# A change to a kernel

A Trainium2 kernel in raw Bass. Each change is traced through the code before it is run; then its result is given, and at the end why.

## The inputs

From the reference program:

~~~python
kernel_name = 'mk_conv_attn_hybrid_d4_conv_nchw128_r4_ca248a'
~~~

The reference program's inputs, by name, type and shape:

~~~text
x: float32 [16, 32, 16, 16]
L0_conv_A: float32 [16, 16]
L0_conv_Bm: float32 [16, 64]
L0_conv_Cm: float32 [64, 16]
L0_conv_D: float32 [64]
L0_conv_W_in: float32 [64, 32]
L0_conv_b_in: float32 [64]
L0_conv_W_out: float32 [32, 64]
L0_conv_b_out: float32 [32]
L0_conv_gamma: float32 [32]
L0_conv_beta: float32 [32]
L1_conv_w1: float32 [16, 32]
L1_conv_b1: float32 [16]
L1_conv_a1: float32 []
L1_conv_w2: float32 [16, 32]
L1_conv_b2: float32 [16]
L1_conv_a2: float32 []
L1_conv_wa: float32 [32, 32]
L1_conv_ba: float32 [32]
L1_conv_aa: float32 []
L2_attn_wq: float32 [32, 32]
L2_attn_wk: float32 [32, 32]
L2_attn_wv: float32 [32, 32]
L2_attn_wo: float32 [32, 32]
L2_attn_lora_A_q: float32 [8, 32]
L2_attn_lora_B_q: float32 [32, 8]
L2_attn_lora_A_k: float32 [8, 32]
L2_attn_lora_B_k: float32 [32, 8]
L2_attn_lora_A_v: float32 [8, 32]
L2_attn_lora_B_v: float32 [32, 8]
L2_ffn_W: float32 [32, 32]
L2_ffn_V: float32 [32, 32]
L2_ffn_gamma: float32 [32]
L2_ffn_beta: float32 [32]
L3_attn_fwd_in_proj: float32 [32, 164]
L3_attn_fwd_conv_w: float32 [96, 4]
L3_attn_fwd_conv_b: float32 [96]
L3_attn_fwd_A_log: float32 [4]
L3_attn_fwd_dt_bias: float32 [4]
L3_attn_fwd_D: float32 [4]
L3_attn_fwd_norm_w: float32 [64]
L3_attn_fwd_out_proj: float32 [64, 32]
L3_attn_bwd_in_proj: float32 [32, 164]
L3_attn_bwd_conv_w: float32 [96, 4]
L3_attn_bwd_conv_b: float32 [96]
L3_attn_bwd_A_log: float32 [4]
L3_attn_bwd_dt_bias: float32 [4]
L3_attn_bwd_D: float32 [4]
L3_attn_bwd_norm_w: float32 [64]
L3_attn_bwd_out_proj: float32 [64, 32]
L3_ffn_ffn_w1: float32 [33, 19, 32, 128]
L3_ffn_ffn_b1: float32 [33, 19, 128]
L3_ffn_ffn_w2: float32 [33, 19, 128, 32]
L3_ffn_ffn_b2: float32 [33, 19, 32]
L3_ffn_wq: float32 [33, 19, 32, 32]
L3_ffn_wk: float32 [33, 19, 32, 32]
L3_ffn_wv: float32 [33, 19, 32, 32]
L3_ffn_wo: float32 [33, 19, 32, 32]
L3_ffn_attn_mask: bool [33, 19]
L3_ffn_ffn_mask: bool [33, 19]
~~~

## The kernel

This version passes the check below. Parts that the changes do not touch are left out, as marked.

~~~python
from contextlib import ExitStack
import numpy as np
import concourse.bass as bass
from concourse import mybir
ALU = mybir.AluOpType
ACT = mybir.ActivationFunctionType
F32 = mybir.dt.float32
BF16 = mybir.dt.bfloat16
U32 = mybir.dt.uint32
I32 = mybir.dt.int32
AX = mybir.AxisListType.X
P = 128
B, C, T = 16, 32, 256
G = P // C
J = B // G
N = J * T
HALF = N // 2
TT = T // P
HEADS = 4
HD = C // HEADS
E2 = 2 * C
NS = 16
PH = E2 // HEADS
K = 4
NB, NOPS, HID = 33, 19, 128
ARENA = 29696
STATES = B * (T + 1)
BANKS = 8
STEP_BANK = HALF // B
assert BANKS * STEP_BANK == T
UNITS = 3 * B
STEPS = (4, 3, 3)
assert np.prod(STEPS) >= NB
EPS = 1e-5
MASKED = -1e30
ROWS = 2 * G * HEADS
WEIGHTS = [
    ("ident", P), ("centre", P), ("avg_by_group", G), ("block", P), ("eps", 1), ("one", 1),
    ("L0_W_in", P), ("L0_BmT", P), ("L0_AT", P), ("L0_Cm", P), ("L0_W_outT", P),
    ("L0_D", 1), ("L0_b_in", 1), ("L0_W_inT", E2), ("L0_beta", 1), ("L0_gamma", 1), ("L0_b_out", 1),
    ("L1_w1T", P), ("L1_w2T", P), ("L1_waT", P),
    ("L1_b1", 1), ("L1_b2", 1), ("L1_ba", 1), ("L1_a1", 1), ("L1_a2", 1), ("L1_aa", 1),
    ("neg_ident", P), ("ones32", C), ("group_mask", G),
    ("L2_wqT", P), ("L2_wkT", P), ("L2_wvT", P),
    ("L2_A_q", P), ("L2_A_k", P), ("L2_A_v", P), ("L2_B_qT", P), ("L2_B_kT", P), ("L2_B_vT", P),
    ("cos", T), ("sin", T), ("head_mask", G * HEADS), ("L2_wo_by_head", C),
    ("F_WT", P), ("F_VT", P), ("F_gamma", 1), ("F_beta", 1), ("avg_g", P),
    ("M_dtW", 2 * ROWS), ("M_dt_bias", 1), ("M_A_log", 1), ("M_sign", 1),
    ("key_rows", G), ("query_ones", G), ("query_rows", HEADS), ("key_minus_ones", HEADS), ("avg_e", 2 * C),
]
for _d in ("fwd", "bwd"):
    WEIGHTS += [(f"{_d}_proj", E2 + 2 * NS), (f"{_d}_taps", E2 + 2 * NS), (f"{_d}_z", 2 * P), (f"{_d}_bx", 1),
                (f"{_d}_bB", 1), (f"{_d}_bC", 1), (f"{_d}_D", 1), (f"{_d}_norm", 1), (f"{_d}_out", 2 * C)]
COL = {}
NW = 0
for _n, _w in WEIGHTS:
    COL[_n] = (NW, _w)
    NW += _w
CONSTS = [("identb", P), ("zeros", P), ("mask_above", P), ("mask_below", P), ("zeros2", P)]
CCOL = {}
NC = 0
for _n, _w in CONSTS:
    CCOL[_n] = (NC, _w)
    NC += _w
def hybrid_block(nc, x, weights, consts, w1, b1, w2, b2, wq, wk, wv, wo, attn_mask, ffn_mask, out):
    with ExitStack() as ctx:
        def sb(name, shape, dt=F32):
            return ctx.enter_context(nc.sbuf_tensor(name, shape, dt))
        class Signals(dict):
            def __missing__(self, what):
                self[what] = ctx.enter_context(nc.semaphore("s_" + what.replace(" ", "_")))
                return self[what]
        s = Signals()
        class Chain:
            def __init__(self, eng, sem):
                self.eng, self.sem, self.n = eng, sem, 0
            def __call__(self, ins):
                self.n += 1
                ins.then_inc(self.sem, 1)
                self.eng.wait_ge(self.sem, self.n)
        ps = ctx.enter_context(nc.psum_tensor("ps", [P, 8, HALF], F32))
        wsb = sb("wsb", [P, NW])
        csb = sb("csb", [P, NC], BF16)
        def W(name, rows=P):
            at, w = COL[name]
            return wsb[0:rows, at:at + w]
        def CB(name, rows=P):
            at, w = CCOL[name]
            return csb[0:rows, at:at + w]
        def CB_pair(first, second):
            assert CCOL[first][0] + CCOL[first][1] == CCOL[second][0]
            return csb[:, CCOL[first][0]:CCOL[second][0] + CCOL[second][1]]
        def banks(a, b):
            return ps[:, a:b, :].rearrange("p a b -> p (a b)")
        X = sb("X", [P, N])
        xc = sb("xc", [P, N])
        sq = sb("sq", [P, N])
        sigma = sb("sigma", [P, J * TT * G])
        xn = sb("xn", [P, N])
        u_w = sb("u_w", [P, P])
        g1 = sb("g1", [P, P])
        g2 = sb("g2", [P, P])
        d_wout = sb("d_wout", [E2, P])
        z_b = sb("z_b", [E2, 1])
        u_b = sb("u_b", [P, 1])
        o_b = sb("o_b", [P, 1])
        bn6 = sb("bn6", [P, J, 6])
        mv = sb("mv", [P, J, 2])
        rstd = sb("rstd", [P, J])
        prob = sb("prob", [P, 2, 3 * HALF])
        prob6 = prob[:].rearrange("p a (b c) -> p (a b) c", c=HALF)
        oat = sb("oat", [P, N])
        lora = sb("lora", [P, 3, P])
        den = sb("den", [P, N])
        vt = sb("vt", [P, J * TT, P])
        arena = sb("arena", [P, ARENA])
        states = arena[:, ARENA - STATES:].rearrange("p (g j t) -> p g j t", g=G, j=J)
        class Arena:
            def __init__(self):
                self.at = 0
            def __call__(self, *dims):
                n = int(np.prod(dims))
                v = arena[:, self.at:self.at + n]
                self.at += n
                assert self.at <= ARENA - STATES
                names = " ".join("abcd"[:len(dims)])
                if len(dims) == 1:
                    return v
                return v.rearrange(f"p ({names}) -> p {names}", **dict(zip("abcd", dims)))
        at = Arena()
        pr = at(3, N)
        pm = at(3, N)
        e2z = at(G, J, T)
        by_query1 = at(3, HALF)
        softmax1 = at(3, 4, TT)
        at = Arena()
        wqkv = sb("wqkv", [P, 3, P])
        wrot = sb("wrot", [P, 2, P])
        qk = at(2, N)
        qrs = at(N)
        kz = at(G * HEADS, J, T)
        by_query = at(3, HALF)
        softmax = at(3, 4, HEADS)
        nm = sb("nm", [P, 2, P], BF16)
        fst = sb("fst", [P, 8])
        at = Arena()
        xs = at(J, G, T + K - 1)
        wx = at(2, E2)
        wbc = at(2, 2, C)
        wout = at(2, 2 * C)
        xf = at(J, 2 * T)
        xdt = at(J * TT, G, HEADS, 2 * PH)
        bp = at(N)
        cp = at(N)
        bz = at(G, J, T)
        drow = bz.rearrange("p a b c -> p a (b c)")
        dtt = at(J * TT, 2 * ROWS)
        zf = at(J, 2 * T)
        yg = at(J, 2 * T)
        decay = at(3, HALF)
        gram = at(3, HALF)
        cs = at(J, T + 1)
        c3 = sb("c3", [P, J, T + 1], BF16)
        by_token = sb("by_token", [P, HEADS * N], BF16)
        low = lambda t: t.bitcast(BF16).rearrange("p (a n) -> p a n", n=N)
        key_side = ((low(xc[:]), low(sq[:])), (low(den[:]), low(vt[:].rearrange("p a b -> p (a b)"))))
        prob_flat = prob[:].rearrange("p a b -> p (a b)")
        query_side = (by_token[:].rearrange("p (h n) -> p h n", h=HEADS), low(prob_flat[:, 0:2 * N]))
        projected = prob_flat[:, 2 * N:3 * N]
        xr = x.rearrange("(j g) c h w -> (g c) j (h w)", g=G)
        Xj = X[:].rearrange("p (j t) -> p j t", j=J)
        def halves(t):
            return [t[:, h * HALF:(h + 1) * HALF] for h in range(2)]
        def norm_tensor(pe, n):
            for h in range(2):
                pe.wait_ge(s["X ready"], n + 1)
                nc.tensor.matmul(ps[:, h, :], W("centre"), halves(X)[h], start=True, stop=True).then_inc(s["centred"], 1)
            for h in range(2):
                pe.wait_ge(s["squares"], 2 * n + h + 1)
                for jt in range(h * 4, h * 4 + 4):
                    mm = nc.tensor.matmul(ps[:, 6 + h, jt * G:(jt + 1) * G], sq[:, jt * P:(jt + 1) * P], W("avg_by_group"),
                                          start=True, stop=True)
                mm.then_inc(s["variance"], 1)
            for h in range(2):
                pe.wait_ge(s["1/sigma"], 2 * n + h + 1)
                for jt in range(h * 4, h * 4 + 4):
                    mm = nc.tensor.matmul(ps[:, 2 + h, (jt % 4) * P:(jt % 4 + 1) * P],
                                          sq[:, jt * P:(jt + 1) * P], W("ident"),
                                          start=True, stop=True)
                mm.then_inc(s["1/sigma rows"], 1)
        def norm_vector(dve, n):
            for h in range(2):
                dve.wait_ge(s["squares"], 2 * n + h + 1)
                nc.vector.tensor_copy(halves(xc)[h], ps[:, h, :]).then_inc(s["centred copy"], 1)
            for h in range(2):
                dve.wait_ge(s["sigma"], 2 * n + h + 1)
                cols = sigma[:, h * 4 * G:(h + 1) * 4 * G]
                nc.vector.reciprocal(cols, cols).then_inc(s["1/sigma by token"], 1)
                dve.wait_ge(s["1/sigma by token"], 2 * n + h + 1)
                nc.vector.tensor_copy(halves(sq)[h].rearrange("p (a c) -> p a c", c=C),
                                      cols.unsqueeze(2).to_broadcast([P, 4 * G, C])).then_inc(s["1/sigma"], 1)
            for h in range(2):
                dve.wait_ge(s["1/sigma rows"], 2 * n + h + 1)
                dve.wait_ge(s["centred copy"], 2 * n + h + 1)
                nc.vector.tensor_tensor(halves(xn)[h], halves(xc)[h], ps[:, 2 + h, :], ALU.mult).then_inc(s["normalised"], 1)
        def norm_scalar(act, n):
            act.preload_act_table(ACT.Sqrt)
            for h in range(2):
                act.wait_ge(s["centred"], 2 * n + h + 1)
                nc.scalar.activation(halves(sq)[h], ps[:, h, :], ACT.Square).then_inc(s["squares"], 1)
            for h in range(2):
                act.wait_ge(s["variance"], 2 * n + h + 1)
                cols = slice(h * 4 * G, (h + 1) * 4 * G)
                nc.scalar.activation(sigma[:, cols], ps[:, 6 + h, cols], ACT.Sqrt, bias=W("eps")).then_inc(s["sigma"], 1)
        xnj = xn[:].rearrange("p (j t) -> p j t", j=J)
        def bank_fill(n, k, g, rows, w_in):
            mm = nc.tensor.matmul(ps[0:rows, k, g * P:(g + 1) * P], w_in[:, C * g:C * g + rows],
                                  xnj[:, :, STEP_BANK * k:STEP_BANK * (k + 1)], start=(g == 0), stop=True, skip_group_check=True)
            if g == G - 1:
                mm.then_inc(s["bank filled"], 1)
        def bank_out(k, g, rows, w_out):
            mm = nc.tensor.matmul(ps[C * g:C * g + C, k, 0:P], w_out, states[0:rows, g, :, STEP_BANK * k + 1:STEP_BANK * (k + 1) + 1],
                                  start=True, stop=True)
            if g == G - 1:
                mm.then_inc(s["bank out"], 1)
        def step_columns(k, rows, t):
            return ps[0:rows, k, :].rearrange("p (b t) -> p b t", t=STEP_BANK)[:, :, t]
        def recur_tensor(pe, n, rows, w_in, w_state, w_out):
            for t in range(T):
                k, r = t // STEP_BANK, t % STEP_BANK
                if r == 0 and n == 0:
                    pe.wait_ge(s["bank biased"], k + 1)
                if t > 0:
                    pe.wait_ge(s["state"], n * T + t)
                nc.tensor.matmul(step_columns(k, rows, r), w_state, states[0:rows, :, :, t].rearrange("p g j -> p (g j)"),
                                 start=False, stop=True, skip_group_check=True).then_inc(s["pre-state"], 1)
                if k > 0 and r in (4, 7, 10, 13):
                    bank_out(k - 1, (r - 4) // 3, rows, w_out)
                if k < BANKS - 1 and r in (17, 20, 23, 26):
                    if n == 0 and k + 1 == 6 and r == 17:
                        pe.wait_ge(s["L0 skip added"], 2)
                    if n == 1 and STEP_BANK * (k + 1) == P and r == 17:
                        pe.wait_ge(s["F input"], 2)
                    bank_fill(n, k + 1, (r - 17) // 3, rows, w_in)
            pe.wait_ge(s["state"], (n + 1) * T)
            for g in range(G):
                bank_out(BANKS - 1, g, rows, w_out)
        def recur_scalar(act, n, rows, func):
            for t in range(T):
                act.wait_ge(s["pre-state"], n * T + t + 1)
                nc.scalar.activation(states[0:rows, :, :, t + 1].rearrange("p g j -> p (g j)"),
                                     step_columns(t // STEP_BANK, rows, t % STEP_BANK), func).then_inc(s["state"], 1)
        def add_bank_out(dve, n, k):
            dve.wait_ge(s["bank out"], BANKS * n + k + 1)
            cols = Xj[:, :, STEP_BANK * k:STEP_BANK * (k + 1)]
            return nc.vector.tensor_tensor(cols, cols, ps[:, k, 0:P].rearrange("p (j t) -> p j t", j=J), ALU.add)
        def gate(dve, link, d, j):
            dve.wait_ge(s["M products"], 3 * B * d + 12 * (j + 1))
            link(nc.vector.scalar_tensor_tensor(yg[:, j, :], xf[:, j, :], W(("fwd", "bwd")[d] + "_D"), ps[:, 6 + j % 2, :],
                                                ALU.mult, ALU.add))
            dve.wait_ge(s["M z"], 4 * (d + 1))
            nc.vector.tensor_tensor(yg[:, j, :], yg[:, j, :], zf[:, j, :], ALU.mult).then_inc(s["M y"], 1)
        def decay_part(link, d, part):
            rows, dst = cs[ROWS * d:ROWS * (d + 1), :, :], c3[ROWS * part:ROWS * (part + 1), :, :]
            link(nc.vector.tensor_copy(dst, rows))
            if part < 2:
                link(nc.vector.tensor_tensor(rows, rows, dst, ALU.subtract))
        def decay_operand(d, k):
            sums = c3[:, :, 1 - d:1 - d + T]
            if k < G:
                return nc.vector.tensor_scalar(key_side[d][k // 2][:, k % 2, :].rearrange("p (j t) -> p j t", j=J), sums,
                                               W("key_rows")[:, k:k + 1], W("query_ones")[:, k:k + 1], ALU.mult, ALU.add)
            h = k - G
            return nc.vector.tensor_scalar(query_side[d][:, h, :].rearrange("p (j t) -> p j t", j=J), sums,
                                           W("query_rows")[:, h:h + 1], W("key_minus_ones")[:, h:h + 1], ALU.mult, ALU.add)
        at = Arena()
        w1z = at(G, HID)
        w1s = at(HID)
        w4 = at(4, C)
        wbd = at(4, P)
        hidden = at(2 * G, HALF)
        rq = at(2, N)
        rkz = at(G, J, T)
        rmb = at(J * TT * G)
        w2s = at(C)
        b1s = at(1)
        b2s = at(1)
        h0 = sb("h0", [C, C])
        best = sb("best", [1, 8])
        op_at = sb("op_at", [1, 8], U32)
        masks = sb("masks", [1, 2, NB * NOPS], I32)
        flags = prob[0:1].rearrange("p a b -> p (a b)")[:, 0:(NB + 1) * NOPS].rearrange("p (n o) -> p n o", n=NB + 1)
        skipped = sb("skipped", [1, NOPS])
        acting = sb("acting", [1, (NB + 1) * NOPS], I32)
        rnm = nm[0:J * TT * G]
        def routed(name, eng, attention, feed_forward, pick=None):
            count = [eng.alloc_register(f"n_{what}") for what in ("pick", "attention", "ffn")]
            for r in count:
                eng.reg_mov(r, 0)
            op, at, use_a, use_f = (eng.alloc_register(r) for r in ("op", "block", "attention_mask", "ffn_mask"))
            eng.wait_ge(s["op picked"], 1)
            eng.reg_load(op, op_at[0:1, 0:1])
            eng.reg_load(at, acting[0:1, bass.ds(nc.s_assert_within(eng.snap(op), 0, NOPS - 1), 1)])
            def step():
                i = nc.s_assert_within(eng.snap(at), 0, NB - 1)
                o = nc.s_assert_within(eng.snap(op), 0, NOPS - 1)
                at_op = nc.s_assert_within(i * NOPS + o, 0, NB * NOPS - 1)
                eng.reg_load(use_a, masks[0:1, 0, bass.ds(at_op, 1)])
                eng.reg_load(use_f, masks[0:1, 1, bass.ds(at_op, 1)])
                with eng.If_ne(use_a, 0):
                    attention(i, o, eng.snap(count[1]))
                    eng.reg_add(count[1], count[1], 1)
                eng.reg_add(count[0], count[0], 1)
                with eng.If_ne(use_f, 0):
                    feed_forward(i, o, eng.snap(count[2]), eng.snap(count[0]))
                    eng.reg_add(count[2], count[2], 1)
                if pick is not None:
                    with eng.If_eq(use_f, 0):
                        pick(eng.snap(count[0]))
                eng.wait_ge(s["op picked"], eng.snap(count[0]) + 1)
                eng.sem_inc(s[name + " saw the pick"], 1)
                eng.reg_load(op, op_at[0:1, 0:1])
                after = nc.s_assert_within(eng.snap(at) * NOPS + NOPS + eng.snap(op), 0, (NB + 1) * NOPS - 1)
                eng.reg_load(at, acting[0:1, bass.ds(after, 1)])
            outer, middle, inner = STEPS
            with eng.Fori(0, outer), eng.If_lt(at, NB), eng.Fori(0, middle), eng.If_lt(at, NB), eng.Fori(0, inner), eng.If_lt(at, NB):
                step()
        M_BLOCKS = (((0, 0), (0, 1), (1, 1)), ((0, 0), (1, 0), (1, 1)))
        block = ctx.enter_context(nc.Block())
        @block.sync
        def _(sp):
            sp.dma_start(Xj, xr).then_inc(s["x loaded"], 16)
            l0 = COL["L1_w1T"][0]
            sp.dma_start(wsb[:, 0:l0], weights[:, 0:l0]).then_inc(s["L0 weights loaded"], 16)
            sp.dma_start(wsb[:, l0:], weights[:, l0:]).then_inc(s["weights loaded"], 16)
            sp.dma_start(csb[:], consts).then_inc(s["consts loaded"], 16)
            sp.dma_start(masks[:, 0, :], attn_mask.rearrange("(a n) o -> a (n o)", a=1)).then_inc(s["masks loaded"], 16)
            sp.dma_start(masks[:, 1, :], ffn_mask.rearrange("(a n) o -> a (n o)", a=1)).then_inc(s["masks loaded"], 16)
            sp.wait_ge(s["M weights"], 1)
            sp.wait_ge(s["normalised"], 8)
            for i in range(K):
                for g in range(G):
                    sp.dma_start(xs[C * i:C * i + C, :, g, K - 1 - i:K - 1 - i + T],
                                 xn[C * g:C * g + C, :].rearrange("p (j t) -> p j t", j=J)).then_inc(s["M stack"], 16)
            sp.wait_ge(s["normalised"], 10)
            def attention(i, op, n):
                for m, w in enumerate((wq, wk, wv, wo)):
                    sp.dma_start(w4[:, m, :], w[bass.ds(i, 1), bass.ds(op, 1), :, :].rearrange("a b c d -> (a b) c d")
                                 .to_broadcast([G, C, C])).then_inc(s["R attention weights"], 16)
            def feed_forward(i, op, n, step):
                at = (bass.ds(i, 1), bass.ds(op, 1))
                sp.dma_start(w1s, w1[at[0], at[1], :, :].rearrange("a b c d -> (a b) c d").to_broadcast([G, C, HID]))\
                    .then_inc(s["R first weights"], 16)
                sp.wait_ge(s["R ffn written"], n * 2)
                sp.dma_start(b1s, b1[at[0], at[1], :].rearrange("a b (c d) -> (a b c) d", d=1)).then_inc(s["R ffn weights"], 16)
                sp.dma_start(w2s, w2[at[0], at[1], :, :].rearrange("a b c d -> (a b c) d")).then_inc(s["R ffn weights"], 16)
                sp.dma_start(b2s, b2[at[0], at[1], :].rearrange("a b (c d) -> (a b) c d", d=1).to_broadcast([G, C, 1]))\
                    .then_inc(s["R ffn weights"], 16)
            routed("sync", sp, attention, feed_forward)
            sp.wait_ge(s["X ready"], 6)
            sp.dma_start(out.rearrange("(j g) c h w -> (g c) j (h w)", g=G), Xj).then_inc(s["stored"], 16)
            sp.wait_ge(s["stored"], 16)
        @block.tensor
        def _(pe):
            pe.wait_ge(s["L0 weights loaded"], 16)
            nc.tensor.matmul(ps[:, 4, 0:P], W("L0_W_in", E2), W("L0_BmT", E2), start=True, stop=True)
            nc.tensor.matmul(ps[:, 4, P:2 * P], W("L0_Cm", E2), W("L0_W_outT", E2), start=True, stop=True)
            nc.tensor.matmul(ps[0:E2, 5, 0:1], W("L0_W_inT", C), W("L0_beta", C), start=True, stop=True).then_inc(s["L0 folds"], 1)
            pe.wait_ge(s["L0 z bias"], 1)
            nc.tensor.matmul(ps[:, 4, 2 * P:3 * P], W("L0_W_in", E2), d_wout[:], start=True, stop=True)
            nc.tensor.matmul(ps[:, 5, 2:3], W("L0_BmT", E2), z_b[:], start=True, stop=True)
            nc.tensor.matmul(ps[:, 5, 1:2], d_wout[:], z_b[:], start=True, stop=True).then_inc(s["L0 folds"], 1)
            norm_tensor(pe, 0)
            pe.wait_ge(s["L0 weights"], 1)
            pe.wait_ge(s["normalised"], 2)
            for g in range(G):
                bank_fill(0, 0, g, NS, u_w[:])
            for h in range(2):
                nc.tensor.matmul(ps[:, 6 + h, :], g2[:], halves(xn)[h], start=True, stop=True).then_inc(s["L0 skip"], 1)
            recur_tensor(pe, 0, NS, u_w[:], W("L0_AT", NS)[:, 0:NS], g1[0:NS, 0:C])
            pe.wait_ge(s["weights loaded"], 16)
            for i, w in enumerate("qkv"):
                mm = nc.tensor.matmul(ps[:, 0, i * P:(i + 1) * P], W("L2_A_" + w, HD), W(f"L2_B_{w}T", HD), start=True, stop=True)
            mm.then_inc(s["lora products"], 1)
            pe.wait_ge(s["gn done"], 1)
            for i, w in enumerate(("L1_w2T", "L1_w1T", "L1_waT")):
                for h in range(2):
                    nc.tensor.matmul(ps[:, 2 * i + h, :], W(w), halves(xn)[h], start=True, stop=True).then_inc(s["L1 proj"], 1)
            queries = pm[:, 1, :].rearrange("p (j t) -> p j t", j=J)
            pe.wait_ge(s["L1 prelu"], 2)
            for b in range(B + 4):
                if b < B:
                    j, g = b // G, b % G
                    if b < G:
                        pe.wait_ge(s["L1 keys"], b + 1)
                    if b >= 3:
                        pe.wait_ge(s["L1 exp"], b - 2)
                    for qt in range(TT):
                        mm = nc.tensor.matmul(ps[:, b % 3, qt * T:(qt + 1) * T], queries[:, j, qt * P:(qt + 1) * P], e2z[:, g, j, :],
                                              start=True, stop=True)
                    mm.then_inc(s["L1 scores"], 1)
                if b == 1:
                    pe.wait_ge(s["L1 prelu"], 3)
                    for jt in range(J * TT):
                        mm = nc.tensor.matmul(ps[:, 6 + jt // 4, (jt % 4) * P:(jt % 4 + 1) * P], pm[:, 2, jt * P:(jt + 1) * P],
                                              W("ident"), is_transpose=True, start=True, stop=True)
                    mm.then_inc(s["values turned"], 1)
                if 2 <= b < B + 2:
                    v = b - 2
                    pe.wait_ge(s["L1 probabilities"], v + 1)
                    if v >= 3:
                        pe.wait_ge(s["L1 turned saved"], v - 2)
                    for i in range(4):
                        mm = nc.tensor.matmul(ps[:, 3 + v % 3, i * P:(i + 1) * P], by_query1[:, v % 3, i * P:(i + 1) * P],
                                              W("ident"), is_transpose=True, start=True, stop=True)
                    mm.then_inc(s["L1 turned"], 1)
                if b >= 7 and b % G == 3:
                    j = (b - 7) // G
                    pe.wait_ge(s["L1 turned saved"], G * (j + 1))
                    pe.wait_ge(s["values by token"], 1)
                    for qt in range(TT):
                        c0 = (j % 2) * T + qt * P
                        for kt in range(TT):
                            for g in range(G):
                                mm = nc.tensor.matmul(ps[C * g:C * g + C, 6 + j // 2, c0:c0 + P], vt[:, j * TT + kt, C * g:C * g + C],
                                                      prob6[:, (j * G + g) % 6, (qt * TT + kt) * P:(qt * TT + kt + 1) * P],
                                                      start=(kt == 0), stop=(kt == TT - 1))
                    mm.then_inc(s["L1 pv"], 1)
            norm_tensor(pe, 1)
            pe.wait_ge(s["L2 weights"], 1)
            pe.wait_ge(s["normalised"], 4)
            for i, w in enumerate((wqkv[:, 1, :], wrot[:, 1, :], wqkv[:, 0, :], wrot[:, 0, :])):
                for h in range(2):
                    mm = nc.tensor.matmul(ps[:, 2 * i + h, :], w, halves(xn)[h], start=True, stop=True)
                mm.then_inc(s["L2 proj"], 1)
            pe.wait_ge(s["L2 rotated"], 1)
            for jt in range(J * TT):
                mm = nc.tensor.matmul(ps[:, jt // 4, (jt % 4) * P:(jt % 4 + 1) * P], xn[:, jt * P:(jt + 1) * P], wqkv[:, 2, :],
                                      start=True, stop=True)
            mm.then_inc(s["L2 proj"], 1)
            pe.wait_ge(s["consts loaded"], 16)
            pe.wait_ge(s["L2 values by token"], 1)
            pe.wait_ge(s["L2 rotated"], 2)
            q = qk[:, 0, :].rearrange("p (j t) -> p j t", j=J)
            for u in range(UNITS + 5):
                if u < UNITS:
                    b, part = u // 3, u % 3
                    j, g = b // G, b % G
                    if b < G and part == 0:
                        pe.wait_ge(s["L2 keys"] if g % 2 else s["L2 keys scalar"], g // 2 + 1)
                    if u >= 3:
                        pe.wait_ge(s["L2 exp"], u - 2)
                    bank = ps[:, part, :]
                    if part == 0:
                        nc.tensor.matmul(bank, CB("identb"), CB("mask_above").unsqueeze(1).to_broadcast([P, HEADS, P]),
                                         start=True, stop=False)
                        for h in range(HEADS):
                            mm = nc.tensor.matmul(bank[:, h * P:(h + 1) * P], q[:, j, 0:P], kz[:, g * HEADS + h, j, 0:P],
                                                  start=False, stop=(h == HEADS - 1))
                    else:
                        for h in range(2):
                            nc.tensor.matmul(bank[:, h * T:(h + 1) * T], q[:, j, P:T],
                                                  kz[:, g * HEADS + 2 * (part - 1) + h, j, :], start=(h == 0), stop=False)
                        mm = nc.tensor.matmul(bank.rearrange("p (h k) -> p h k", h=2)[:, :, P:T], CB("identb"),
                                              CB("mask_above").unsqueeze(1).to_broadcast([P, 2, P]), start=False, stop=True)
                    mm.then_inc(s["L2 scores"], 1)
                if u >= 2 and u - 2 < UNITS:
                    v = u - 2
                    pe.wait_ge(s["L2 probabilities"], v + 1)
# ... lines 470 to 474 left out
                    mm.then_inc(s["L2 turned"], 1)
                if u >= 5 and (u - 5) % 3 == 0 and (u - 5) // 3 < B:
                    b = (u - 5) // 3
                    j, g = b // G, b % G
                    pe.wait_ge(s["L2 turned saved"], 3 * (b + 1))
                    if b >= 2:
                        pe.wait_ge(s["L2 added"], b - 1)
                    for qt, kt in ((0, 0), (1, 0), (1, 1)):
                        for h in range(HEADS):
# ... lines 484 to 487 left out
                    mm.then_inc(s["L2 pv"], 1)
                if u >= 7 and (u - 7) % 3 == 0:
                    b = (u - 7) // 3
                    pe.wait_ge(s["L2 attended"], b + 1)
# ... lines 492 to 498 left out
            nc.tensor.matmul(ps[:, 6, 0:2], W("avg_g"), fst[:, 0:2], start=True, stop=True).then_inc(s["F stats"], 1)
            pe.wait_ge(s["F input"], 1)
            for g in range(G):
                bank_fill(1, 0, g, C, W("ident"))
# ... lines 503 to 508 left out
            def project_x(d):
                off = (K - 1) * d
                for gp in range(2):
                    for h in range(2):
                        for gl in range(2):
                            mm = nc.tensor.matmul(ps[E2 * gl:E2 * (gl + 1), 2 * gp + h, :], wx[:, d, :],
                                                  xs[:, 2 * h:2 * h + 2, 2 * gp + gl, off:off + T], start=True, stop=True)
                        mm.then_inc(s["M x proj"], 1)
            def project_z(d):
                for gp in range(2):
                    for h in range(2):
                        nc.tensor.matmul(ps[:, 2 * gp + h, :], W(("fwd", "bwd")[d] + "_z")[:, gp * P:(gp + 1) * P], halves(xn)[h],
                                         start=True, stop=True).then_inc(s["M z proj"], 1)
            def project_out(d):
                pe.wait_ge(s["M squares"], J * (d + 1))
                for bank, lhs, rhs, done in ((4, W("avg_e"), zf, s["M mean squares"]), (6, wout[:, d, :], yg, s["M out"])):
                    for h in range(2):
                        for gp in range(2):
                            mm = nc.tensor.matmul(ps[2 * C * gp:2 * C * (gp + 1), bank + h, :], lhs,
                                                  rhs[:, 2 * h:2 * h + 2, gp * T:(gp + 1) * T], start=True, stop=True)
                        mm.then_inc(done, 1)
# ... lines 530 to 539 left out
            for d in range(2):
# ... lines 541 to 572 left out
                for n in range(3 * B + 2):
                    if n < 3 * B:
# ... lines 575 to 579 left out
                        if n % 3 == 0:
# ... lines 581 to 584 left out
                            for i, (sk, tq) in enumerate(blocks):
                                mm = nc.tensor.matmul(ps[:, 4 + b % 2, i * P:(i + 1) * P], bz[:, g, j, sk * P:(sk + 1) * P],
                                                      cpj[:, j, tq * P:(tq + 1) * P], start=(i == 0), stop=(i == 2))
                            mm.then_inc(s["M CB"], 1)
                        diag = st_ == tt_
                        if diag:
                            nc.tensor.matmul(ps[:, n % 4, :], CB("identb"),
                                             CB("mask_below" if d == 0 else "mask_above").unsqueeze(1).to_broadcast([P, HEADS, P]),
                                             start=True, stop=False)
                        keys, queries = j * T + st_ * P, j * T + tt_ * P
                        nc.tensor.matmul(ps[:, n % 4, :], key_side[d][g // 2][:, g % 2, keys:keys + P],
                                         query_side[d][:, :, queries:queries + P], start=not diag, stop=True)\
                            .then_inc(s["M exponent"], 1)
                    if n >= 2:
# ... lines 599 to 602 left out
                        last = m % 3 == (d if tt_ == 0 else 2)
                        if m % 12 == 0 and 4 * d + j >= 2:
                            pe.wait_ge(s["M y"], 4 * d + j - 1)
                        pe.wait_ge(s["M gram"], 3 * B * d + m + 1)
                        c0 = (g // 2) * T + tt_ * P
                        y = [ps[E2 * (g % 2) + C * pair:E2 * (g % 2) + C * (pair + 1), 6 + j % 2, c0:c0 + P] for pair in range(2)]
                        for i in range(2):
                            for pair in range(2):
                                h = 2 * pair + i
                                mm = nc.tensor.matmul(y[pair], xdt[:, j * TT + st_, g, h, :], gram[:, m % 3, h * P:(h + 1) * P],
                                                      start=(first and i == 0), stop=(last and i == 1))
                        mm.then_inc(s["M products"], 1)
            project_out(1)
            norm_tensor(pe, 4)
            def attention(i, op, n):
# ... lines 618 to 642 left out
                for b in range(B + 1):
                    if b < B:
# ... lines 645 to 647 left out
                        for kt in range(TT):
                            nc.tensor.matmul(ps[:, b % 4, kt * T:(kt + 1) * T], rkz[:, g, j, kt * P:(kt + 1) * P], q[:, j, :],
                                             start=(kt == 0), stop=False)
                            for qt in range(TT):
                                row = (j * TT + qt) * G + g
                                for part in range(2):
                                    c0 = kt * T + qt * P
                                    mm = nc.tensor.matmul(ps[:, b % 4, c0:c0 + P],
                                                          CB("identb", rows)[:, row:row + 1].to_broadcast([rows, P]),
                                                          rnm[:, part, :], start=False, stop=(kt == 1 and qt == 1 and part == 1))
                        mm.then_inc(s["R scores T"], 1)
                    if b >= 1:
# ... lines 660 to 693 left out
        def _(act):
# ... lines 695 to 724 left out
            def keys_scalar(g):
                for h in range(HEADS):
                    gh = g * HEADS + h
                    ins = nc.scalar.activation(kz[:, gh, :, :].rearrange("p j t -> p (j t)"), qk[:, 1, :], ACT.Copy,
                                               scale=W("head_mask")[:, gh:gh + 1])
                ins.then_inc(s["L2 keys scalar"], 1)
# ... lines 731 to 767 left out
            def gates(d):
                for k in range(4):
                    gp, h = k // 2, k % 2
                    act.wait_ge(s["M z proj"], 4 * d + k + 1)
                    nc.scalar.activation(zf[:, 2 * h:2 * h + 2, gp * T:(gp + 1) * T],
                                         ps[:, k, :].rearrange("p (j t) -> p j t", j=2), ACT.Silu).then_inc(s["M z"], 1)
            def sigmas(d):
                for h in range(2):
                    act.wait_ge(s["M mean squares"], 2 * d + h + 1)
                    nc.scalar.activation(halves(oat)[h], halves(oat)[h] if d == 0 else ps[:, 4 + h, :], ACT.Sqrt, bias=W("eps"))\
                        .then_inc(s["M sigma"], 1)
            def squares(d, j):
                act.wait_ge(s["M y"], J * d + j + 1)
                nc.scalar.activation(zf[:, j, :], yg[:, j, :], ACT.Square).then_inc(s["M squares"], 1)
            gates(0)
            for d in range(2):
# ... lines 784 to 806 left out
                for n in range(3 * B):
# ... lines 808 to 811 left out
                    nc.scalar.activation(decay[:, n % 3, :], ps[:, n % 4, :], ACT.Exp).then_inc(s["M decay"], 1)
                    if n % 12 == 6 and n > 12:
                        squares(d, n // 12 - 1)
                    if d == 1 and n == 2:
                        act.wait_ge(s["M mean squares saved"], 2)
                        sigmas(0)
                        act.preload_act_table(ACT.Exp)
                squares(d, J - 1)
                act.preload_act_table(ACT.Silu if d == 0 else ACT.Sqrt)
            act.wait_ge(s["M forward added"], 1)
            sigmas(1)
            norm_scalar(act, 4)
            def attention(i, op, n):
                for m, dst in enumerate((rq[:, 0, :], rq[:, 1, :], oat[:])):
                    act.wait_ge(s["R proj"], n * 3 + (m + 1))
                    nc.scalar.activation(dst, banks(2 * m, 2 * m + 2), ACT.Copy).then_inc(s["R copied"], 1)
                act.wait_ge(s["R values turned"], n + 1)
                nc.scalar.activation(vt[:].rearrange("p a b -> p (a b)"), banks(6, 8), ACT.Copy).then_inc(s["R values by token"], 1)
                for b in range(B):
                    act.wait_ge(s["R scores T"], n * B + (b + 1))
                    if b >= 2:
                        act.wait_ge(s["R pv"], n * B + (b - 1))
                    nc.scalar.activation(prob[:, b % 2, 0:HALF], ps[:, b % 4, :], ACT.Exp, scale=C ** -0.5).then_inc(s["R exp"], 1)
            def feed_forward(i, op, n, step):
                act.preload_act_table(ACT.Relu)
                act.wait_ge(s["R ffn weights"], n * 48 + 48)
                for k in range(0, 2 * G, 2):
                    act.wait_ge(s["R hidden"], n * 8 + (k + 1))
                    nc.scalar.activation(hidden[:, k, :], ps[:, k % 4, :], ACT.Relu, bias=b1s).then_inc(s["R relu scalar"], 1)
            routed("scalar", act, attention, feed_forward)
        @block.vector
        def _(dve):
            link = Chain(dve, s["vector step"])
            dve.wait_ge(s["x loaded"], 16)
            nc.vector.memset(states[:, :, :, 0:1], 0.0).then_inc(s["X ready"], 1)
            dve.wait_ge(s["L0 weights loaded"], 16)
            nc.vector.tensor_scalar(d_wout[:], W("L0_W_outT", E2), W("L0_D", E2), None, ALU.mult).then_inc(s["L0 d_wout"], 1)
            dve.wait_ge(s["L0 folds"], 1)
            nc.vector.tensor_tensor(z_b[:], W("L0_b_in", E2), ps[0:E2, 5, 0:1], ALU.add).then_inc(s["L0 d_wout"], 1)
            dve.wait_ge(s["L0 d_wout"], 2)
            nc.vector.scalar_tensor_tensor(u_w[:], ps[:, 4, 0:P], W("L0_gamma"), W("block"), ALU.mult, ALU.mult)
            nc.vector.tensor_tensor(g1[:], W("block"), ps[:, 4, P:2 * P], ALU.mult).then_inc(s["L0 z bias"], 1)
            dve.wait_ge(s["L0 folds"], 2)
            nc.vector.scalar_tensor_tensor(g2[:], ps[:, 4, 2 * P:3 * P], W("L0_gamma"), W("block"), ALU.mult, ALU.mult)
            nc.vector.tensor_copy(u_b[:], ps[:, 5, 2:3])
            nc.vector.tensor_tensor(o_b[:], W("L0_b_out"), ps[:, 5, 1:2], ALU.add).then_inc(s["L0 weights"], 1)
            norm_vector(dve, 0)
            def bias_bank(k):
                dve.wait_ge(s["bank filled"], k + 1)
                nc.vector.tensor_scalar(ps[0:NS, k, :], ps[0:NS, k, :], u_b[0:NS], None, ALU.add).then_inc(s["bank biased"], 1)
            bias_bank(0)
            for h in range(2):
                dve.wait_ge(s["L0 skip"], h + 1)
                nc.vector.scalar_tensor_tensor(halves(X)[h], ps[:, 6 + h, :], o_b[:], halves(X)[h], ALU.add, ALU.add)\
                    .then_inc(s["L0 skip added"], 1)
            dve.wait_ge(s["L0 skip added"], 2)
            bias_bank(1)
            dve.wait_ge(s["masks loaded"], 32)
            either = flags.rearrange("p n o -> p (n o)")[:, 0:NB * NOPS]
            link(nc.vector.tensor_tensor(acting[:, 0:NB * NOPS], masks[:, 0, :], masks[:, 1, :], ALU.max))
# ... lines 872 to 876 left out
            link(nc.vector.tensor_copy(acting[:], flags.rearrange("p n o -> p (n o)")))
            for k in range(BANKS):
                if k > 0:
                    add_bank_out(dve, 0, k - 1)
                if 0 < k < BANKS - 1:
                    bias_bank(k + 1)
            link(add_bank_out(dve, 0, BANKS - 1))
            for j in range(J):
                ins = nc.vector.bn_stats(bn6[:, j, :], Xj[:, j, :])
# ... lines 886 to 907 left out
            def prelu(i, slope):
                dve.wait_ge(s["L1 biased"], i + 1)
                link(nc.vector.tensor_scalar(pm[:, i, :], pr[:, i, :], 0.0, W(slope), ALU.min, ALU.mult))
                nc.vector.scalar_tensor_tensor(pm[:, i, :], pr[:, i, :], 0.0, pm[:, i, :], ALU.max, ALU.add)\
                    .then_inc(s["L1 prelu"], 1)
# ... lines 913 to 949 left out
            def keys_vector(g):
                for h in range(HEADS):
                    gh = g * HEADS + h
                    ins = nc.vector.tensor_scalar(kz[:, gh, :, :].rearrange("p j t -> p (j t)"), qk[:, 1, :],
                                                  W("head_mask")[:, gh:gh + 1], None, ALU.mult)
                ins.then_inc(s["L2 keys"], 1)
            for u in range(UNITS + 6):
# ... lines 957 to 960 left out
                if u < UNITS:
# ... lines 962 to 966 left out
                    nc.vector.tensor_scalar(softmax[:, u % 3, 1, 0:heads], softmax[:, u % 3, 0, 0:heads], -HD ** -0.5, None, ALU.mult)\
                        .then_inc(s["L2 minus max"], 1)
                if u >= 1 and u - 1 < UNITS:
                    v = u - 1
                    heads = HEADS if v % 3 == 0 else 2
# ... lines 972 to 974 left out
                    nc.vector.tensor_tensor(rows, rows, softmax[:, v % 3, 3, 0:heads].unsqueeze(2)
                                            .to_broadcast([P, heads, HALF // heads]), ALU.mult).then_inc(s["L2 probabilities"], 1)
                if u >= 6 and (u - 6) % 3 == 0 and (u - 6) // 3 < B:
                    b = (u - 6) // 3
                    dve.wait_ge(s["L2 pv"], b + 1)
                    if b >= G:
                        dve.wait_ge(s["L2 out"], b - G + 1)
                    nc.vector.tensor_copy(oat[:, (b % G) * T:(b % G + 1) * T], ps[:, 6 + b % 2, 0:T]).then_inc(s["L2 attended"], 1)
                if u >= 8 and (u - 8) % 3 == 0:
                    b = (u - 8) // 3
                    dve.wait_ge(s["L2 out"], b + 1)
                    rows = X[C * (b % G):C * (b % G) + C, (b // G) * T:(b // G + 1) * T]
                    ins = nc.vector.tensor_tensor(rows, rows, ps[C * (b % G):C * (b % G) + C, 6 + b % 2, T:2 * T], ALU.add)
                    ins.then_inc(s["L2 added"] if b < B - 1 else s["X ready"], 1)
            norm_vector(dve, 2)
            for h in range(2):
# ... lines 991 to 1005 left out
            for tc in range(TT):
                cols = slice(tc * P, (tc + 1) * P)
                nc.vector.tensor_scalar(xn[:].rearrange("p (j t) -> p j t", j=J)[:, :, cols],
                                        banks(4, 6).rearrange("p (j t) -> p j t", j=J)[:, :, cols], fst[:, 5:6], fst[:, 6:7],
                                        ALU.mult, ALU.add).then_inc(s["F input"], 1)
            nc.vector.memset(wbc.rearrange("p a b c -> p (a b c)"), 0.0)
            nc.vector.memset(xs[:, :, :, 0:K - 1], 0.0)
# ... lines 1013 to 1020 left out
            ins.then_inc(s["M weights"], 1)
            for k in range(BANKS):
                ins = add_bank_out(dve, 1, k)
            ins.then_inc(s["X ready"], 1)
# ... lines 1025 to 1049 left out
            for d, name in enumerate(("fwd", "bwd")):
# ... lines 1051 to 1054 left out
                def times_dt(q):
                    dve.wait_ge(s["M x turned"], 4 * d + q + 1)
                    for i in range(2):
                        ins = nc.vector.tensor_tensor(
                            xdt[:, 2 * q:2 * q + 2].rearrange("p a g (q i) e -> p a (g q) (i e)", i=2)
                            [:, :, :, i * (C + PH):i * (C + PH) + PH],
                            ps[:, q, :].rearrange("p (a r e) -> p a r e", a=2, e=2 * PH)[:, :, :, i * PH:(i + 1) * PH],
                            dtt[:, 2 * q:2 * q + 2, :].rearrange("p a (r i) -> p a r i", i=2)
                            [:, :, d * ROWS // 2:d * ROWS // 2 + 2 * G, i:i + 1].to_broadcast([P, 2, 2 * G, PH]), ALU.mult)
                    return ins
                def split_b(g):
                    nc.vector.tensor_scalar(bz[:, g, :, :].rearrange("p j t -> p (j t)"), bp, W("group_mask")[:, g:g + 1],
                                            None, ALU.mult).then_inc(s["M B split"], 1)
# ... lines 1068 to 1073 left out
                for n in range(3 * B):
                    b, count = n // 3, 3 * B * d + n
                    dve.wait_ge(s["M CB"], B * d + b + 1)
                    dve.wait_ge(s["M decay"], count + 1)
                    if count >= 3:
# ... lines 1079 to 1085 left out
                    if n == 3:
                        split_b(3)
                    if n % 12 == 3 and n > 12:
                        gate(dve, link, d, n // 12 - 1)
                    if d == 0 and n in (6, 9, 12):
                        decay_part(link, 1, n // 3 - 2)
                    if d == 0 and 20 <= n < 20 + G + HEADS:
                        ins = decay_operand(1, n - 20)
                        if n == 20 + G + HEADS - 1:
                            ins.then_inc(s["M decay operands"], 1)
                    if d == 1 and n % 12 == 8:
                        dve.wait_ge(s["M sigma"], 2)
                        cols = slice((n // 12) * T, (n // 12 + 1) * T)
# ... lines 1099 to 1101 left out
                        if n == 44:
                            ins.then_inc(s["M forward added"], 1)
                gate(dve, link, d, J - 1)
            for h in range(2):
# ... lines 1106 to 1114 left out
            def pick(n):
                nc.vector.transpose(h0[:], xn[0:C, 0:C]).then_inc(picks, 1)
                dve.wait_ge(picks, n * 3 + 1)
                dve.sem_inc(s["vector pick step"], 1)
                nc.vector.max(best[:], h0[0:1, 0:NOPS]).then_inc(picks, 1)
                dve.wait_ge(picks, n * 3 + 2)
                dve.sem_inc(s["vector pick step"], 1)
                nc.vector.max_index(op_at[:], best[:], h0[0:1, 0:NOPS]).then_inc(picks, 1)
                dve.wait_ge(picks, n * 3 + 3)
                nc.vector.memset(h0[0:1, 0:1], 0.0).then_inc(s["op picked"], 1)
# ... lines 1125 to 1162 left out
                def out_half(h):
                    dve.wait_ge(s["R ffn out"], n * 8 + 4 * (h + 1))
                    nc.vector.tensor_scalar(halves(xn)[h], ps[:, 4 + h, :], b2s, None, ALU.add).then_inc(s["R ffn written"], 1)
# ... lines 1166 to 1178 left out
def _grouped(w):
    out = np.zeros((P, P), np.float32)
    for g in range(G):
        out[C * g:C * g + w.shape[0], C * g:C * g + w.shape[1]] = w
    return out
def _slots(v):
    out = np.zeros(v.shape[:-1] + (G, C), np.float32)
    out[..., :, :v.shape[-1]] = v[..., None, :]
    return out.reshape(v.shape[:-1] + (P,))
def _pack(a):
    w = np.zeros((P, NW), np.float32)
    def put(name, v):
        at, width = COL[name]
        v = np.asarray(v, np.float32)
        if v.ndim == 1:
            v = v[:, None]
        assert v.shape[1] == width, (name, v.shape)
        w[:v.shape[0], at:at + width] = v
# ... lines 1197 to 1202 left out
    put("avg_g", np.tile(np.eye(C), (G, G)) / G)
# ... lines 1204 to 1212 left out
    put("L0_W_in", np.tile(a["L0_conv_W_in"], (1, G)))
# ... lines 1214 to 1216 left out
    put("L0_W_outT", np.tile(a["L0_conv_W_out"].T, (1, G)))
# ... lines 1218 to 1221 left out
    put("L0_gamma", np.tile(a["L0_conv_gamma"], G))
    put("L0_b_out", np.tile(a["L0_conv_b_out"], G))
# ... lines 1224 to 1232 left out
    for n in "qkv":
        put(f"L2_A_{n}", np.tile(a["L2_attn_lora_A_" + n], (1, G)))
        put(f"L2_B_{n}T", np.tile(a["L2_attn_lora_B_" + n].T, (1, G)))
    freq = (1.0 / np.float32(10000.0) ** (np.arange(0, HD, 2, dtype=np.float32) / HD)).astype(np.float32)
    angle = np.arange(T, dtype=np.float32)[:, None] * freq[None, :]
    put("cos", np.tile(np.repeat(np.cos(angle), 2, axis=1).T, (P // HD, 1)))
    put("sin", np.tile(np.repeat(np.sin(angle), 2, axis=1).T, (P // HD, 1)))
    put("F_WT", _grouped(a["L2_ffn_W"].T))
    put("F_VT", _grouped(a["L2_ffn_V"].T))
    put("F_gamma", np.tile(a["L2_ffn_gamma"], G))
    put("F_beta", np.tile(a["L2_ffn_beta"], G))
    dtw, dtb, alog = (np.zeros(n + (2, 2, G, HEADS), np.float32) for n in ((P,), (), ()))
    for d, name in enumerate(("fwd", "bwd")):
        m = {k: a[f"L3_attn_{name}_{k}"] for k in ("in_proj", "conv_w", "conv_b", "A_log", "dt_bias", "D", "norm_w", "out_proj")}
        taps = m["conv_w"].T if d == 0 else m["conv_w"].T[::-1]
        put(name + "_proj", np.tile(m["in_proj"][:, E2:2 * E2 + 2 * NS], (K, 1)))
# ... lines 1249 to 1253 left out
        put(name + "_bx", np.tile(m["conv_b"][:E2], 2))
        put(name + "_bB", _slots(m["conv_b"][E2:E2 + NS]))
        put(name + "_bC", _slots(m["conv_b"][E2 + NS:]))
        put(name + "_D", np.tile(np.repeat(m["D"], PH), 2))
        put(name + "_norm", np.tile(m["norm_w"], 2))
# ... lines 1259 to 1268 left out
    use, group, head = (v.reshape(-1) for v in np.meshgrid(range(2), range(G), range(HEADS), indexing="ij"))
    of_group, of_head = group[:, None] == np.arange(G), head[:, None] == np.arange(HEADS)
    for name, v in (("key_rows", of_group * use[:, None]), ("query_ones", of_group * (1 - use[:, None])),
                    ("query_rows", of_head * (1 - use[:, None])), ("key_minus_ones", -1 * of_head * use[:, None])):
        put(name, np.tile(v, (3, 1)))
    put("avg_e", np.repeat(np.repeat(np.eye(2), E2, axis=0), C, axis=1) / E2)
    return w
def _pack_consts(dtype):
    c = np.zeros((P, NC), np.float32)
    def put(name, v):
        at, width = CCOL[name]
        c[:v.shape[0], at:at + width] = v
    r = np.arange(P)
    put("identb", np.eye(P))
    put("mask_above", np.where(r[None, :] > r[:, None], MASKED, 0))
    put("mask_below", np.where(r[None, :] < r[:, None], MASKED, 0))
    return c.astype(dtype)
def _words(mask):
    padded = np.zeros(mask.shape + (4,), np.uint8)
    padded[..., 0] = mask.view(np.uint8)
    return padded.view(np.int32)[..., 0]
def kernel(**inputs):
# ... lines 1291 to 1294 left out
    arrays = {
        "x": np.ascontiguousarray(a["x"]),
        "weights": _pack(a),
        "consts": _pack_consts(mybir.dt.np(BF16)),
        "w1": a["L3_ffn_ffn_w1"], "b1": a["L3_ffn_ffn_b1"], "w2": a["L3_ffn_ffn_w2"], "b2": a["L3_ffn_ffn_b2"],
        "wq": a["L3_ffn_wq"], "wk": a["L3_ffn_wk"], "wv": a["L3_ffn_wv"], "wo": a["L3_ffn_wo"],
# ... lines 1301 to 1303 left out
    args = {k: nc.dram_tensor(k, v.shape, mybir.dt.from_np(v.dtype), kind="ExternalInput").ap() for k, v in arrays.items()}
    args["out"] = nc.dram_tensor("out", (B, C, 16, 16), F32, kind="ExternalOutput").ap()
# ... lines 1306 to 1308 left out
~~~

## The check

Each version is built for the chip and then run in the instruction-level simulator with its race detector on. The run must end, and the outputs must be finite and agree with the reference within bounds. A version can fail by a data race, a semaphore race, a deadlock, NaN or inf, wrong values, a read of memory that it has not written, or a refusal by the build. The simulator fills memory that was never written with NaN and refuses most reads of bytes that still belong to an earlier tile.

## Change 1, to the kernel above

~~~diff
--- before.py
+++ after.py
@@ -31,6 +31,8 @@
 UNITS = 3 * B
 STEPS = (4, 3, 3)
 assert np.prod(STEPS) >= NB
+SPARE_ROWS, SPARE_COLS = 32, 256
+SPARE_NOT_AT = (4, 7, 10, 13, 17, 20, 23, 26)
 EPS = 1e-5
 MASKED = -1e30
 ROWS = 2 * G * HEADS
@@ -225,7 +227,11 @@
                 mm.then_inc(s["bank out"], 1)
         def step_columns(k, rows, t):
             return ps[0:rows, k, :].rearrange("p (b t) -> p b t", t=STEP_BANK)[:, :, t]
+        def spare_matmul(k):
+            nc.tensor.matmul(ps[P - SPARE_ROWS:P, k, 0:SPARE_COLS], CB("identb")[:, P - SPARE_ROWS:P],
+                             CB_pair("mask_above", "mask_below")[:, 0:SPARE_COLS], start=True, stop=True)
         def recur_tensor(pe, n, rows, w_in, w_state, w_out):
+            pe.wait_ge(s["consts loaded"], 16)
             for t in range(T):
                 k, r = t // STEP_BANK, t % STEP_BANK
                 if r == 0 and n == 0:
@@ -234,6 +240,8 @@
                     pe.wait_ge(s["state"], n * T + t)
                 nc.tensor.matmul(step_columns(k, rows, r), w_state, states[0:rows, :, :, t].rearrange("p g j -> p (g j)"),
                                  start=False, stop=True, skip_group_check=True).then_inc(s["pre-state"], 1)
+                if r not in SPARE_NOT_AT:
+                    spare_matmul(k)
                 if k > 0 and r in (4, 7, 10, 13):
                     bank_out(k - 1, (r - 4) // 3, rows, w_out)
                 if k < BANKS - 1 and r in (17, 20, 23, 26):
~~~

### Trace

1. The diff, hunk by hunk:
 - New constants `SPARE_ROWS`, `SPARE_COLS` and `SPARE_NOT_AT`.
 - New `spare_matmul(k)`: writes `ps[96:128, k, 0:256]` and reads `csb`, with no increment.
 - `recur_tensor` gains `pe.wait_ge(s["consts loaded"], 16)` at its head.
 - Every step whose r is outside the eight listed values issues one spare after the state matmul.

2. Are the operands legal and written? `CB("identb")[:, 96:128]` is [128, 32] in bf16. Offsets from CONSTS are identb 0, zeros 128, mask_above 256, mask_below 384, zeros2 512. `CB_pair` already exists; its assertion is 256+128 == 384, and it gives [128, 256] in bf16. The output is [32, 256] fp32, 1 KiB inside a 2 KiB bank, starting at partition 96, a legal column tile that `bank_out` with g=3 also uses. The bytes come from `sp.dma_start(csb[:], consts)`, and the new wait for the full 16 covers them. No printed line rewrites `csb`.

3. Can the wait hang? The SP queue issues x, L0 weights, weights and consts before its first wait, `sp.wait_ge(s["M weights"], 1)`. The consts DMA needs nothing from PE. In the second call the value is already 16. One DMA is the only incrementer printed, so no other increment can satisfy the wait.

4. Does `start=True` clear the recurrence's written bits? Steps accumulate with `start=False` onto `ps[0:rows, k, :]`; rows is 16 for n=0 and 32 for n=1. Both lie in quadrant 0. The Trainium skill's PSUM page gives the cleared region as the bank times the quadrants written, here partitions 96 to 127. The L1 product loop relies on the same rule: with kt=0, g=0 to 3 each start in one bank's four quadrants, and kt=1 then accumulates in quadrant 0. The bits of the bank fill survive.

5. Does the spare collide with ScalarE? At t=0, PE issues the state matmul, which increments `pre-state`, then spare(0). `recur_scalar` may meanwhile read `ps[0:16, 0, ...]`. Nothing orders the two, and the bank is shared. The bytes are disjoint, and the quadrants are 3 against 0. The same page reports that different quadrants of one bank run clean. For n=1 the reader spans partitions 0 to 31, still quadrant 0. `bias_bank(k)` also stays in partitions 0 to 15 and precedes the first step of bank k through `bank biased`.

6. Does the spare damage data that VectorE reads from all partitions? At k=1, r=4, 7, 10, 13, `bank_out(0, g)` writes bank 0. Spares then target bank 1, so bank 0 receives none after t=31. The g=3 output, partitions 96 to 127 and columns 0:128, overwrites the spare with `start=True`, and `add_bank_out` waits for `bank out`. At the end, t=255 issues spare(7), then PE waits for the last state and issues the four outputs of bank 7. Matmuls complete in program order on TensorE, so the output wins.

7. Could an earlier reader still hold quadrant 3?
 - n=0: banks 0 to 3 are released by `normalised` at 2, and banks 4 and 5 by `L0 weights`.
 - Banks 6 and 7 are read by the skip additions. PE waits for `L0 skip added` at 2 at k=5, r=17, before spare(6).
 - n=1: `F input` at 1 precedes bank 0. `F input` at 2 is awaited at k=3, r=17, before bank 4; the spare into bank 5 comes later still.
 Some F lines are left out. However, spare(k) always follows the fill of bank k, so a reader over all partitions would already have met that fill.

8. Do leftovers matter? The identity times the masks gives 0 or about -1e30, finite. Columns 128 to 255 of partitions 96 to 127 keep them. After n=0, `lora products` writes bank 0 columns 0:384 with `start=True`, and L1 projections write banks 0 to 5 in full. `L1 scores` and the turns also start afresh. After n=1, `project_x` writes banks 0 to 3 with `start=True`. In `bank_out`, start clears any stale bits before use. No printed reader meets the leftovers.

9. PE neighbours: the spare uses all 128 rows while the state matmul uses row tile 0. Their outputs are in different quadrants, so the different-row-tile collision on one bank and quadrant does not arise. The spare against `bank_out` g=3 of the same bank shares its quadrant, but both stationary operands start at partition 0, so both have row tile 0, and matmuls complete in program order on TensorE. An open group in quadrant 0 is not disturbed, since the spare writes only quadrant 3.

10. Weighing: no certain fault remains. The riskiest new access is spare(k) writing the bank that ScalarE is reading; `ps[P - SPARE_ROWS:P, k, 0:SPARE_COLS]` against `ps[0:rows, k, :]` keeps them in different quadrants. A checker counting whole banks would object, but the stated rule does not. The forecast is a pass.

Verdict before the run: it passes the check (chance of passing: 83 in 100).

### Result

The version passed the check. It also gave the right result on a Trainium2 chip.

## Why change 1 passed

A near version failed with a data race:

~~~text
PsumBankConflict: PSUM bank conflict (core 0): PE WRITE(ps) and the earlier DVE READ(ps) both use PSUM bank 0, partitions 0-31, and nothing orders them: the earlier instruction is DVE instruction #483 and engine PE is only synchronized with DVE instructions through #471.
Prior Instruction I-7700 : DVE TensorTensor wait:S[s_bank_out]>=9 out=[dt.float32@X_set:[[1024, 128], [256, 4], [1, 32]]] in=[dt.float32@X_set:[[1024, 128], [256, 4], [1, 32]], dt.float32@ps_set:[[4096, 128], [1, 128]]] op=AluOpType.add 
[cut]
~~~

From that version to this one:

~~~diff
--- before.py
+++ after.py
@@ -229,15 +229,10 @@
             return ps[0:rows, k, :].rearrange("p (b t) -> p b t", t=STEP_BANK)[:, :, t]
         def spare_matmul(k):
-            nc.tensor.matmul(ps[0:SPARE_ROWS, (k + 2) % BANKS, 0:SPARE_COLS], CB("identb")[:, 0:SPARE_ROWS],
+            nc.tensor.matmul(ps[P - SPARE_ROWS:P, k, 0:SPARE_COLS], CB("identb")[:, P - SPARE_ROWS:P],
                              CB_pair("mask_above", "mask_below")[:, 0:SPARE_COLS], start=True, stop=True)
         def recur_tensor(pe, n, rows, w_in, w_state, w_out):
+            pe.wait_ge(s["consts loaded"], 16)
             for t in range(T):
                 k, r = t // STEP_BANK, t % STEP_BANK
-                if n == 0 and t == 0:
-                    pe.wait_ge(s["consts loaded"], 16)
-                if n == 0 and k == 4 and r == 0:
-                    pe.wait_ge(s["L0 skip added"], 2)
-                if n == 1 and k == 2 and r == 0:
-                    pe.wait_ge(s["F input"], 2)
                 if r == 0 and n == 0:
                     pe.wait_ge(s["bank biased"], k + 1)
@@ -246,9 +241,13 @@
                 nc.tensor.matmul(step_columns(k, rows, r), w_state, states[0:rows, :, :, t].rearrange("p g j -> p (g j)"),
                                  start=False, stop=True, skip_group_check=True).then_inc(s["pre-state"], 1)
-                if t % STEP_BANK not in SPARE_NOT_AT:
+                if r not in SPARE_NOT_AT:
                     spare_matmul(k)
                 if k > 0 and r in (4, 7, 10, 13):
                     bank_out(k - 1, (r - 4) // 3, rows, w_out)
                 if k < BANKS - 1 and r in (17, 20, 23, 26):
+                    if n == 0 and k + 1 == 6 and r == 17:
+                        pe.wait_ge(s["L0 skip added"], 2)
+                    if n == 1 and STEP_BANK * (k + 1) == P and r == 17:
+                        pe.wait_ge(s["F input"], 2)
                     bank_fill(n, k + 1, (r - 17) // 3, rows, w_in)
             pe.wait_ge(s["state"], (n + 1) * T)
~~~

A spare is a `start=True` write next to readers it never signals, so the easiest break is the drain of a bank by `add_bank_out`, which reads all 128 partitions. It holds because `ps[P - SPARE_ROWS:P, k, 0:SPARE_COLS]` targets the bank being stepped. Every spare into bank k is issued before that bank's `bank_out`, and VectorE reads only after `dve.wait_ge(s["bank out"], BANKS * n + k + 1)`.

The near version wrote `(k + 2) % BANKS`. In the second recurrence k=6 gives bank 0, whose drain is the printed DVE read: 8*1+0+1 = 9, its wait value. Nothing makes PE wait for that drain. In the first recurrence `pe.wait_ge(s["bank biased"], k + 1)` does so indirectly: `bias_bank(6)` follows `add_bank_out(dve, 0, 4)` on VectorE. That wait is only under `n == 0`. The message names the DVE read; the PE write's trip is likely, being cut.

Using bank k then requires another quadrant: ScalarE reads partitions 0 to 15 of it in the first recurrence. The deciding rule, that different quadrants of one bank do not collide and that start clears only the quadrants written, is in the Trainium skill's PSUM page. The message's "partitions 0-31" fits it.

The trace in hindsight. Step 6 decided it: after t=31 bank 0 receives no spare, and the drain waits for `bank out`. That is exactly the order the near version lost. 

Some claims rested on lines left out: the second `recur_tensor` call, so rows 32 for n=1 is inferred from `bank_fill(1, 0, g, C, W("ident"))`, and the F readers in step 7. The result settles step 10's doubt about a checker that counts whole banks, since spares share bank k with ScalarE's reads and pass. The chip run gave the right result, which agrees with the quadrant rule of steps 4 and 5.

To carry over. When extra matmuls write PSUM during a pipelined loop, check for every trip, with the modulo and in each call, that the last reader of that bank and quadrant is awaited by PE, since a wait under `n == 0` does not cover the readers of the second call.
